# A change to a kernel

A Trainium2 kernel in raw Bass. Each change is traced through the code before it is run; then its result is given, and at the end why.

## The inputs

From the reference program:

~~~python
kernel_name = 'mk_vit_tower_d1_tok_img768_r4_e944db'
~~~

The reference program's inputs, by name, type and shape:

~~~text
x: float32 [64, 4, 96, 96]
L0_tok_ln1_g: float32 [4096]
L0_tok_ln1_b: float32 [4096]
L0_tok_W_proj: float32 [4096, 192]
L0_tok_b_proj: float32 [192]
L0_tok_ln2_g: float32 [192]
L0_tok_ln2_b: float32 [192]
L0_attn_theta: float32 [96]
L0_attn_W_combine: float32 [192, 96]
L0_ffn_router_w: float32 [8, 192]
L0_ffn_Wg: float32 [8, 768, 192]
L0_ffn_Wu: float32 [8, 768, 192]
L0_ffn_Wd: float32 [8, 192, 768]
~~~

## The kernel

This version passes the check below. Parts that the changes do not touch are left out, as marked.

~~~python
import math
from contextlib import ExitStack
import concourse.bass as bass
from concourse import mybir
def vit_tower(nc, x, ln1_g, ln1_b, w_proj, b_proj, ln2_g, ln2_b, theta, w_comb, router,
              w_exp, out, slot_x):
    f32 = mybir.dt.float32
    f16 = mybir.dt.float16
    bf16 = mybir.dt.bfloat16
    i32 = mybir.dt.int32
    u32 = mybir.dt.uint32
    ALU = mybir.AluOpType
    ACT = mybir.ActivationFunctionType
    AX = mybir.AxisListType.X
    TILES, P, KT, TOKX = x.shape
    TOK = TOKX - 1
    ONE_Q = TOK // 32 * 32
    D = w_proj.shape[1]
    D2 = D - P
    KD = KT * P
    SEQ = 9
    IMGS = TOK // SEQ
    SPARE = 128
    NTOK = out.shape[0] - SPARE
    LAST = NTOK - (TILES - 1) * TOK
# ... lines 26 to 29 left out
    HA = HEADS // HB
# ... lines 31 to 33 left out
    E, _, EW = w_exp.shape
    HID = 768
    W2 = 2 * HID
    BLK = 256
    STEPS = HID // BLK
    HT = BLK // P
    CHUNK = P
    MORE = (2 * NTOK - 1) // CHUNK
    CHUNKS = E + MORE
    ROW = D + (P - D2) + 2
    NP = 8
# ... lines 45 to 47 left out
    GROUPS = [(0, 2), (2, 4), (4, 5)]
    EPS = 1e-5
    BIG = 512.0
    MAGIC = 1.5 * 2.0 ** 23
# ... lines 52 to 54 left out
    RSQRT_SEED = float(0x5F1FFFF9)
    RSQRT_FIRST = 0.703952253
    RSQRT_BACK = (2.38924456, 3.0 / RSQRT_FIRST ** 2)
    RSQRT_GAIN = 0.5 * (1 + 3.2e-7) * RSQRT_FIRST ** 3
# ... lines 59 to 65 stand in the diff
        return 1.0 / (RSQRT_GAIN * times) ** 2
    def on_pool(n):
        return n < POOL_PIECES
    def splits_of(n, pool):
        return sum(on_pool(i) == pool for i in range(n + 1))
    def splits(n):
        return splits_of(n, on_pool(n))
    def spread(ap, dim, n):
        shape = list(ap.shape)
        shape[dim] = n
        return ap.broadcast_to(shape)
    ctx = ExitStack()
    with ctx:
        def sb(name, shape, dt=f32):
            return ctx.enter_context(nc.sbuf_tensor(name, shape, dt))
        def sem(name):
            return ctx.enter_context(nc.semaphore(name))
# ... lines 83 to 91 left out
        GS = 4
# ... lines 93 to 97 left out
        def carve(size, dt=f32):
            nonlocal at
            at += size
            assert at <= E * EW
            return flat[:, at - size:at].bitcast(dt)
        diff = carve(P, i32)
        part = carve(TOK, i32)
        imgd = carve(TOK, i32).rearrange("p (i r) -> p i r", i=IMGS)
        mask_f = carve(3 * TOK).rearrange("p (a t) -> p a t", a=3)
        blank = carve(ROW)
        spare_row = carve(MORE, i32)
        theta_b = carve(Q)
        e1_i = carve(E, i32)
        c_iota_i = carve(MORE * E, i32).rearrange("p (c e) -> p c e", e=E)
        home_i = carve(E, i32)
        away_i = carve(E, i32)
# ... lines 114 to 118 left out
        share = sb("share", [P, 1])
# ... lines 120 to 123 left out
        before = sb("before", [P, P], bf16)
        mask = sb("mask", [P, 2, TOK], f16)
        c_iota = sb("c_iota", [P, MORE, E])
        home = sb("home", [P, E])
        away = sb("away", [P, E])
        pow8 = sb("pow8", [P, MORE])
        e_valid = sb("e_valid", [P, TILES, E])
        row_no = sb("row_no", [P, TILES])
# ... lines 132 to 175 left out
        xs = sb("xs", [P, TILES, 2, ROW])
# ... lines 177 to 180 left out
        gexp = sb("gexp", [P, TILES])
        wsel = sb("wsel", [P, 3, TILES])
        hot = sb("hot", [P, 2, TILES, E])
        either = sb("either", [P, TILES + 1, E], bf16)
        place = sb("place", [P, TILES + 1, E])
        val = sb("val", [P, TILES, E])
        slot_val = sb("slot_val", [P, TILES, E])
        full = sb("full", [P, E])
        HALF = E // 2
        cum = sb("cum", [P, 2, HALF + E])
        base = sb("base", [P, E])
        posm = sb("posm", [P, 2, TILES, E])
        posf = sb("posf", [P, 2, TILES])
        posi = sb("posi", [P, 2, TILES], u32)
        cmp = sb("cmp", [P, MORE, E])
        cexp = sb("cexp", [P, MORE])
        word = sb("word", [P, 1])
        wordi = sb("wordi", [P, 1], i32)
        wboth = sb("wboth", [P, 3, TILES, E])
        meta = sb("meta", [P, TILES, E, 3], f16)
# ... lines 201 to 208 left out
        xc = reuse_shared(4 * ROW).rearrange("p (j w) -> p j w", j=4)
        x1h = reuse_shared(2 * CHUNK, f16).rearrange("p (j k t) -> p j k t", j=2, k=2)
        x1l = reuse_shared(CHUNK, f16).rearrange("p (j t) -> p j t", j=2)
        act = reuse_shared(2 * BLK).rearrange("p (j n) -> p j n", j=2)
        hid = reuse_shared(2 * BLK).rearrange("p (j n) -> p j n", j=2)
        hh = reuse_shared(BLK, f16).rearrange("p (j h t) -> p j h t", j=2, h=HT)
        hl = reuse_shared(BLK, bf16).rearrange("p (j h t) -> p j h t", j=2, h=HT)
# ... lines 216 to 225 left out
        BANK = 512
        ps = ctx.enter_context(nc.psum_tensor("ps", [P, 8 * BANK], f32))
        def pcol(b, off, n, rows=P):
            return ps[0:rows, b * BANK + off:b * BANK + off + n]
# ... lines 230 to 241 left out
        def scratch(g, n, off=0):
# ... lines 243 to 254 left out
        blank_out = sem("blank_out")
        pool_consts = sem("pool_consts")
# ... lines 257 to 285 left out
        xs_ready = sem("xs_ready")
# ... lines 287 to 289 left out
        xnT_done = sem("xnT_done")
        xnT_ready = sem("xnT_ready")
# ... lines 292 to 305 stand in the diff
        xh_ready = sem("xh_ready")
        xcT_ready = sem("xcT_ready")
        gu_done = sem("gu_done")
# ... lines 309 to 317 stand in the diff
        vchain = sem("vchain")
        pchain = sem("pchain")
# ... lines 320 to 325 stand in the diff
            if j >= 1:
                eng.wait_ge(sq_used_vec if vec_ssq(t) else sq_used_pool, (NG - 1) * (t // 2) + j)
# ... lines 328 to 338 left out
        def wait_split(eng, n):
            for pool in (True, False):
                if count := splits_of(n, pool):
                    eng.wait_ge(split_pool if pool else split_vec, count)
        def wait_rows(eng, c):
            d = c - E
            eng.wait_ge(xc_in[d % 4], 16 * (d // 4 + 1))
        def take_rest(eng, ops, n):
            e, j = divmod(n, NP)
            to = 2 * e * EW + j * PW
            if e < ACT_EXPERTS:
                eng.wait_ge(hi_done, n + 1)
            else:
                eng.wait_ge(high_in[e - ACT_EXPERTS], 16)
                eng.wait_ge(stage_in[n % STAGES], 16 * (n // STAGES + 1))
            ops.tensor_tensor(lo_w[:, to + EW:to + EW + PW], stage[:, n % STAGES, :], hi_w[:, to:to + PW],
                              ALU.subtract).then_inc(split_pool if on_pool(n) else split_vec, 1)
        block = ctx.enter_context(nc.Block())
        @block.sync
        def _(sp):
            def load_x(t, q):
                ks = slice(q * KT // XQ, (q + 1) * KT // XQ)
                wait_tok(sp, t - 2, q)
                sp.wait_ge(sq_ready, squared(t - 2, (q + 1) * NG // XQ - 1))
                if t < 4:
                    sp.wait_ge(sq_ready, squared(1, (q + 1) * NG // XQ - 1))
                sp.dma_start(xbuf[:, t % 2, ks, :], x[t, :, ks, :]).then_inc(x_in[t % 2][q], 16)
            def load_w(j):
                ks = slice(j * KC, (j + 1) * KC)
                sp.dma_start(wraw[:, ks, :], wsrc[:, ks, :]).then_inc(w_in[j], 16)
            def load_pieces(n0, n1):
                for n in range(n0, n1):
                    e, j = divmod(n, NP)
                    k = n % STAGES
                    if n >= STAGES:
                        sp.wait_ge(split_pool if on_pool(n - STAGES) else split_vec, splits(n - STAGES))
                    sp.dma_start(stage[:, k, :], w_exp[e, :, j * PW:(j + 1) * PW]).then_inc(stage_in[k], 16)
            sp.dma_start(gcol[:, :], ln1_g).then_inc(gain_in, 16)
            sp.dma_start(bcol[:, :], ln1_b).then_inc(bias_in, 16)
            wsrc = w_proj.rearrange("(p k) d -> p k d", p=P)
            for j in range(NW):
                ks = slice(j * KC, (j + 1) * KC)
                load_w(j)
                for t in range(2):
                    sp.dma_start(xbuf[:, t, ks, :], x[t, :, ks, :]).then_inc(first_in[t][j], 16)
            for dst, src in ((theta_b, theta), (bproj_b, b_proj), (ln2g_b, ln2_g), (ln2b_b, ln2_b)):
                sp.dma_start(dst[:, :], spread(src.rearrange("(o n) -> o n", o=1), 0, P)).then_inc(consts_in, 16)
            sp.dma_start(wcomb[:, :], w_comb).then_inc(consts_in, 16)
            sp.dma_start(rt1[:, :], router[0:P, :]).then_inc(consts_in, 16)
            sp.dma_start(rt2[:, :], router[P:D, :]).then_inc(consts_in, 16)
# ... lines 389 to 402 left out
            load_pieces(9, 11)
            load_x(4, 1)
            load_x(4, 2)
            load_pieces(11, 13)
            load_x(4, 3)
            load_pieces(13, 15)
            sp.wait_ge(pool_consts, 1)
            slots = slot_x.rearrange("(c p) w -> p c w", p=CHUNK)[:, E:CHUNKS, :]
            sp.dma_start(slots[:, :, 0:ROW], spread(blank[:, :].rearrange("p (o w) -> p o w", o=1), 1, MORE)).then_inc(blank_out, 16)
            sp.dma_start(out[NTOK:NTOK + SPARE, :], blank[0:SPARE, 0:D]).then_inc(blank_out, 16)
            load_pieces(15, 22)
            sp.wait_ge(blank_out, 32)
            sp.dma_start(slots[:, :, ROW - 2:ROW - 1].bitcast(i32), spare_row[:, :].rearrange("p (c o) -> p c o", o=1),
                         allow_slow_non_contiguous=True).then_inc(blank_out, 16)
            load_pieces(22, 44)
            sp.wait_ge(xn_ready, len(GROUPS))
            for a, n, rows in ((0, TILES - 1, TOK), (TILES - 1, 1, LAST)):
                sp.dma_start(out[a * TOK:a * TOK + n * rows, :].rearrange("(t p) d -> p t d", p=rows),
                             h1[0:rows, a:a + n, :]).then_inc(out_base, 16)
            load_pieces(44, NP * E)
            sp.wait_ge(scattered, 16 * 2 * TILES)
            for c in range(E, CHUNKS):
                d = c - E
                if d >= 4:
                    sp.wait_ge(y_out[(c - 4) % YB], 16 * ((c - 4) // YB + 1))
                sp.dma_start(xc[:, d % 4, :], slot_x[c * CHUNK:(c + 1) * CHUNK, :]).then_inc(xc_in[d % 4], 16)
            for j in range(YB):
                sp.wait_ge(y_out[j], 16 * (CHUNKS // YB))
        @block.gpsimd
        def _(pool):
            steps = [0]
            def link(ins):
                steps[0] += 1
                ins.then_inc(pchain, 1)
                pool.wait_ge(pchain, steps[0])
# ... lines 438 to 451 left out
            for b in range(HB):
                r = slice(32 * b, 32 * b + 32)
                link(g.iota(part[r, :], pattern=[[0, TOK]], base=0, channel_multiplier=1))
                link(g.iota(imgd[r, :, :], pattern=[[1, IMGS], [0, SEQ]], base=0, channel_multiplier=-1))
            g.iota(e1_i[:, :], pattern=[[1, E]], base=1, channel_multiplier=0)
            g.iota(c_iota_i[:, :, :], pattern=[[1, MORE], [0, E]], base=0, channel_multiplier=0)
            g.iota(home_i[:, :], pattern=[[CHUNK, E]], base=0, channel_multiplier=0)
            g.iota(away_i[:, :], pattern=[[-CHUNK, E]], base=(E - 1) * CHUNK, channel_multiplier=0)
            g.iota(validi[:, :], pattern=[[TOK, TILES]], base=0, channel_multiplier=1)
            g.iota(spare_row[:, :], pattern=[[0, MORE]], base=NTOK, channel_multiplier=1).then_inc(pool_consts, 1)
            pool.wait_ge(pool_consts, 1)
            def square_adds(t, j0, j1):
                acc = ssq(t)
                for j in range(j0, j1):
                    pool.wait_ge(sq_ready, squared(t, j))
# ... lines 467 to 470 left out
            def rests(n0, n1):
                for n in range(n0, n1):
                    if on_pool(n):
                        take_rest(pool, g, n)
            def low_parts(gr):
# ... lines 476 to 478 left out
                g.tensor_tensor(parts[0:TOK, t0:t1, P + P:], xs[0:TOK, t0:t1, 0, 0:P], parts[0:TOK, t0:t1, 0:P],
                                ALU.subtract).then_inc(parts_ready, 1)
# ... lines 481 to 510 left out
            pool.wait_ge(blank_out, 48)
# ... lines 512 to 515 left out
            for t in range(TILES):
                for k in range(2):
                    g.iota(xs[:, t, k, ROW - 2:ROW - 1].bitcast(i32), pattern=[[0, 1]], base=t * TOK, channel_multiplier=1)
            rests(24, 30)
            low_parts(0)
            low_parts(1)
# ... lines 522 to 578 stand in the diff
                    rows = TOK if t < TILES - 1 else LAST
                    pool.indirect_dma_start(
                        out=slot_x, out_offset=bass.IndirectOffsetOnAxis(ap=posi[0:rows, k, t:t + 1], axis=0),
                        in_=xs[0:rows, t, k, :], in_offset=None).then_inc(scattered, 16)
            def add_out(c):
                pool.wait_ge(y_ready, c + 1)
                if c < E:
                    rows = slot_row[:, c:c + 1]
                else:
                    wait_rows(pool, c)
                    rows = xc[:, (c - E) % 4, ROW - 2:ROW - 1].bitcast(u32)
                if c:
                    pool.wait_ge(y_out[(c - 1) % YB], 16 * ((c - 1) // YB + 1))
# ... lines 592 to 610 stand in the diff
            a = nc.scalar
            def squares(t, j0, j1):
                for j in range(j0, j1):
                    wait_x(sc, t, j)
                    if j == 0:
                        if t == 2:
                            sc.wait_ge(csum_ready, 1)
                        elif t > 2:
                            sc.wait_ge(ssq_done, 5 - t)
                    elif t < 2:
                        wait_added(sc, t, j - 1)
                    elif j > 2:
                        wait_added(sc, t, j - 2)
                    else:
                        wait_added(sc, j % 2 if t == 2 else t - 1, NG - 1 if t == 2 or j == 1 else NG - 2)
                    dst = ssq(t) if j == 0 else term(t, j)
                    a.activation(dst, xbuf[:, t % 2, j * GS:(j + 1) * GS, 0:TOK], ACT.Square).then_inc(sq_ready, 1)
            def high_parts(n0, n1):
                for n in range(n0, min(n1, ACT_EXPERTS * NP)):
                    e, j = divmod(n, NP)
                    to = 2 * e * EW + j * PW
                    if n == NP * 2:
                        sc.wait_ge(csum_ready, 1)
                    sc.wait_ge(stage_in[n % STAGES], 16 * (n // STAGES + 1))
                    a.copy(hi_w[:, to:to + PW], stage[:, n % STAGES, :]).then_inc(hi_done, 1)
            def cosine_of(gr):
                t0, t1 = GROUPS[gr]
                n = t1 - t0
                sc.wait_ge(angle_ready, gr + 2)
                a.activation(in_group(gr, n * Q, n * Q, TOK), in_group(gr, 0, n * Q, TOK), ACT.Sin,
                             bias=halfpi[0:TOK, 0:1], scale=-FULL_TURN).then_inc(cos_ready, 1)
            def repeat(gr, l):
                t0, t1 = GROUPS[gr]
                n = t1 - t0
                sc.wait_ge(halves_ready, 2 * gr + l + 1)
                if gr == 2 and l == 0:
                    sc.wait_ge(qT_done, 1)
# ... lines 648 to 667 left out
            def rows(g):
# ... lines 669 to 782 left out
            sc.wait_ge(gap_ready, 1)
            a.activation(gexp[0:TOK, :], gap[0:TOK, :], ACT.Exp).then_inc(gexp_ready, 1)
            table(6, ACT.Silu)
            def silu(n):
                sc.wait_ge(gu_done, n + 1)
                if n >= 2:
# ... lines 789 to 803 stand in the diff
                else:
                    wait_rows(sc, c)
                    w = xc[:, (c - E) % 4, ROW - 1:ROW]
                if c >= YB:
                    sc.wait_ge(y_out[c % YB], 16 * (c // YB))
                a.activation(yc[:, c % YB, :], pcol(Y_BANKS[c % 2], 0, D), ACT.Copy, scale=w).then_inc(y_ready, 1)
            rows_high(0)
            both_choices(1)
            for n in range(NSTEP):
                c, r = divmod(n, STEPS)
# ... lines 814 to 825 left out
        def _(dve):
            v = nc.vector
            steps = [0]
            def link(ins):
                steps[0] += 1
                ins.then_inc(vchain, 1)
                dve.wait_ge(vchain, steps[0])
            def rests(n0, n1):
                for n in range(n0, n1):
                    take_rest(dve, v, n)
            def begin(ins):
                steps[0] += 1
                ins.then_inc(vchain, 1)
                return steps[0]
            def rsqrt(t0, n, vv, w):
# ... lines 841 to 894 left out
            def square_adds(t, j0, j1):
                total = pcol(2, 0, GS * TOK).rearrange("p (k t) -> p k t", k=GS)
# ... lines 897 to 1013 left out
            def queries(g):
# ... lines 1015 to 1025 left out
                v.tensor_tensor(low, qs, high, ALU.subtract).then_inc(halves_ready, 1)
# ... lines 1027 to 1034 left out
            def normed(g0, g1):
# ... lines 1036 to 1042 left out
                normalize(g0, t0, t1, lambda t: xs[0:TOK, t, 0, 0:D], lambda t: h1[0:TOK, t, :]).then_inc(xn_ready, g1 - g0)
            def choose(g):
                t0, t1 = GROUPS[g]
                n = t1 - t0
                ts = slice(t0, t1)
                choice = in_group(g, 256, 2 * n, TOK).rearrange("p (t k) -> p t k", k=2)
                first = in_group(g, 256 + 2 * n, n * E, TOK).rearrange("p (t e) -> p t e", e=E)
# ... lines 1050 to 1055 left out
                    last = v.max_index(topi[0:TOK, t, :], top[0:TOK, t, :], logit[0:TOK, t, :])
                link(last)
                link(v.tensor_scalar(choice, topi[0:TOK, ts, 0:2], 1.0, None, ALU.add))
# ... lines 1059 to 1065 stand in the diff
            square_adds(3, 1, 4)
            queries(0)
            square_adds(3, 4, NG)
# ... lines 1069 to 1090 left out
            v.tensor_tensor(gap[0:TOK, :], top[0:TOK, :, 1], top[0:TOK, :, 0], ALU.subtract).then_inc(gap_ready, 1)
            def pick(c, val_c):
                if c >= PB:
                    dve.wait_ge(xcT_done, c - PB + 3)
                v.tensor_tensor(picks(c)[0:TOK], spread(slot1[0:TOK, :].rearrange("p (o c) -> p o c", o=1), 1, TILES),
                                spread(val_c, 2, CHUNK), ALU.is_equal).then_inc(picks_ready, 1)
            dve.wait_ge(ranks_done, 1)
            te = TILES * E
            ranks = pcol(6, 0, te).rearrange("p (t e) -> p t e", e=E)
            chosen = ps[0:TOK, 6 * BANK + te + E:6 * BANK + 2 * te + E].rearrange("p (t e) -> p t e", e=E)
# ... lines 1101 to 1121 stand in the diff
                v.tensor_tensor(x1l[:, c % 2, :], pcol(7, 0, CHUNK), x1h[:, c % 2, 0, :], ALU.subtract)
                v.tensor_tensor(x1h[D2:P, c % 2, 1, :], ps[D2:P, 7 * BANK + CHUNK:7 * BANK + 2 * CHUNK], x1h[D2:P, c % 2, 1, :],
                                ALU.subtract).then_inc(xcT_ready, 1)
            def slot_facts(c):
                dve.wait_ge(xcT_done, c + 3)
                dve.wait_ge(xcT_ready, c + 3)
                facts = pcol(7, 3 * CHUNK, 3)
                v.tensor_scalar(slot_row[:, c:c + 1], facts[:, 0:1], spare_id[:, 0:1], None, ALU.add)
                link(v.tensor_copy(slot_w[:, 1, c:c + 1], facts[:, 1:2]))
                v.scalar_tensor_tensor(slot_w[:, 0, c:c + 1], facts[:, 2:3], 1.0 / 4096, slot_w[:, 1, c:c + 1], ALU.mult, ALU.add).then_inc(meta_read, 1)
            rests(POOL_PIECES, POOL_PIECES + 2)
            rest = POOL_PIECES + 2
            for n in range(NSTEP):
                c, r = divmod(n, STEPS)
                gate(n)
                if n >= 1:
                    hidden_low(n - 1)
                if r == 1 and E <= c + 1 < CHUNKS:
                    rows_low(c + 1)
                if r == 1 and c + 2 < E:
# ... lines 1142 to 1148 stand in the diff
            hidden_low(NSTEP - 1)
        @block.tensor
        def _(pe):
            mm = nc.tensor.matmul
            tr = nc.tensor.transpose
            def embed(t, k0, k1):
                m = TOKX if t == 0 else TOK
                dst = ps[0:m, emb_at(t):emb_at(t) + D + 1]
# ... lines 1157 to 1192 left out
            def scores(t):
# ... lines 1194 to 1196 left out
                for b in range(HB):
                    r = slice(32 * b, 32 * b + 32)
                    dst = ps[0:TOK, (3 + b) * BANK:(3 + b) * BANK + HA * TOK]
# ... lines 1200 to 1279 left out
            pe.wait_ge(q_ready, len(GROUPS))
# ... lines 1281 to 1293 left out
            pe.wait_ge(either_ready, len(GROUPS))
# ... lines 1295 to 1300 left out
            def seat(c):
                for t in range(TILES):
                    rows = TOK if t < TILES - 1 else LAST
                    mm(pcol(7, 3 * CHUNK, 3), picks(c)[0:rows, t, :], meta[0:rows, t, c, :], start=t == 0, stop=t == TILES - 1)
            def turn_rows(c):
                if c:
                    pe.wait_ge(xcT_ready, c)
                if 3 <= c <= E + 2:
                    pe.wait_ge(meta_read, c - 2)
                if 0 <= c - 2 < E:
                    pe.wait_ge(meta_ready, 1)
                    seat(c - 2)
                if c < E:
                    pe.wait_ge(picks_ready, c + 1)
                    pe.wait_ge(parts_ready, len(GROUPS))
                    for part_n in range(3):
                        for t in range(TILES):
                            rows = TOK if t < TILES - 1 else LAST
                            last = mm(pcol(7, part_n * CHUNK, CHUNK), parts[0:rows, t, part_n * P:(part_n + 1) * P], picks(c)[0:rows, t, :],
                                      start=t == 0, stop=t == TILES - 1)
                    last.then_inc(xcT_done, 1)
                else:
                    wait_rows(pe, c)
                    d = c - E
                    tr(pcol(7, 0, CHUNK), xc[:, d % 4, 0:P], ident[:, :])
                    tr(pcol(7, CHUNK, CHUNK), xc[:, d % 4, P:P + CHUNK], ident[:, :]).then_inc(xcT_done, 1)
            turn_rows(0)
            keep_busy(5, 1)
            word_reg = pe.alloc_register("chunk_word")
            offs = [pe.alloc_register(f"expert_off{k}") for k in range(2)]
            TOP = 8 ** MORE - 1
            def offset(c):
                return c * 2 * EW if c < E else pe.snap(offs[c % 2], min_val=0, max_val=(E - 1) * 2 * EW)
            def part_w(which, off, col, n):
                w = hi_w if which == 0 else lo_w
                if isinstance(off, int):
                    at = off + which * EW + col
                    return w[:, at:at + n]
                return w[:, bass.ds(off + (which * EW + col), n)]
            def gate_up(n, off):
# ... lines 1341 to 1348 stand in the diff
                mm(dst, x1h[:, c % 2, 1, :], part_w(0, off, k2, 2 * BLK), start=False, stop=False)
# ... lines 1350 to 1357 stand in the diff
            def down(n, off):
# ... lines 1359 to 1364 stand in the diff
                    k = r * HT + h
                    col = 2 * W2 + k * D
                    end = k == STEPS * HT - 1
# ... lines 1368 to 1375 stand in the diff
                    if c < E:
                        wait_split(pe, NP * (c + 1) - 1)
                    if c == E:
                        pe.wait_ge(word_ready, 1)
                        pe.reg_mov(word_reg, pe.value_load(wordi[0:1, 0:1], min_val=0, max_val=TOP))
                    if c >= E:
                        w0 = pe.snap(word_reg, min_val=0, max_val=TOP)
# ... lines 1383 to 1389 stand in the diff
                if n >= 2:
                    down(n - 2, offset((n - 2) // STEPS))
            down(NSTEP - 2, offset(CHUNKS - 1))
            turn_hidden(NSTEP - 1)
            down(NSTEP - 1, offset(CHUNKS - 1))
def kernel(x, L0_tok_ln1_g, L0_tok_ln1_b, L0_tok_W_proj, L0_tok_b_proj, L0_tok_ln2_g, L0_tok_ln2_b,
# ... lines 1396 to 1399 left out
    P, PATCH, SEQ, IMGS, TILES, BLK = 128, 32, 9, 13, 5, 256
# ... lines 1401 to 1403 left out
    K = tok.shape[1]
    KT = K // P
    TOK = IMGS * SEQ
    full = np.zeros((TILES * TOK, K), tok.dtype)
    full[:B * SEQ] = tok
    full = np.concatenate([full.reshape(TILES, TOK, K), np.ones((TILES, 1, K), tok.dtype)], axis=1)
    xt = full.reshape(TILES, TOK + 1, P, KT).transpose(0, 2, 3, 1)
    Wg, Wu, Wd = (np.asarray(a) for a in (L0_ffn_Wg, L0_ffn_Wu, L0_ffn_Wd))
    E, HID, D = Wg.shape
# ... lines 1413 to 1433 left out
    args.append(nc.dram_tensor("slot_x", (chunks * P, 2 * P + 2), mybir.dt.float32, kind="Internal").ap())
# ... lines 1435 to 1437 left out
~~~

## The check

Each version is built for the chip and then run in the instruction-level simulator with its race detector on. The run must end, and the outputs must be finite and agree with the reference within bounds. A version can fail by a data race, a semaphore race, a deadlock, NaN or inf, wrong values, a read of memory that it has not written, or a refusal by the build. The simulator fills memory that was never written with NaN and refuses most reads of bytes that still belong to an earlier tile.

## Change 1, to the kernel above

~~~diff
--- before.py
+++ after.py
@@ -59,7 +59,7 @@
     EARLY = 4
     YB = 4
     PB = 4
-    POOL_PIECES = 40
+    POOL_PIECES = 38
     ACT_EXPERTS = 3
     XQ = 4
     def scaled_by(times):
@@ -292,14 +292,13 @@
         logits_done = sem("logits_done")
         gap_ready = sem("gap_ready")
         gexp_ready = sem("gexp_ready")
-        hot_ready = sem("hot_ready")
-        share_ready = sem("share_ready")
+        slots_ready = sem("slots_ready")
         either_ready = sem("either_ready")
         ranks_done = sem("ranks_done")
-        place_ready = sem("place_ready")
         meta_ready = sem("meta_ready")
         meta_read = sem("meta_read")
         word_ready = sem("word_ready")
+        ends_ready = sem("ends_ready")
         scattered = sem("scattered")
         xc_in = [sem(f"xc_in{j}") for j in range(4)]
         xcT_done = sem("xcT_done")
@@ -309,9 +308,9 @@
         act_ready = sem("act_ready")
         hid_ready = sem("hid_ready")
         hidT_done = sem("hidT_done")
+        down_step = sem("down_step")
         hh_ready = sem("hh_ready")
         hidT_ready = sem("hidT_ready")
-        down_done = sem("down_done")
         y_ready = sem("y_ready")
         y_out = [sem(f"y_out{j}") for j in range(YB)]
         out_base = sem("out_base")
@@ -320,6 +319,9 @@
         N_CONSTS = 7 * 16
         KC = KT // NW
         NSTEP = CHUNKS * STEPS
+        OWN = E * STEPS
+        def hid_at(n):
+            return pcol(4 + n % 2, 0, BLK)
         def vec_ssq(t):
             return t % 2 == 1
         def wait_added(eng, t, j):
@@ -522,57 +524,6 @@
             rests(30, 31)
             low_parts(2)
             rests(31, POOL_PIECES)
-            pool.wait_ge(hot_ready, len(GROUPS))
-            pool.wait_ge(place_ready, 1)
-            g.tensor_tensor(meta[0:TOK, :, :, 0], spread(row_no[0:TOK, :].rearrange("p (t o) -> p t o", o=1), 2, E),
-                            place[0:TOK, 0:TILES, :], ALU.subtract)
-            pool.wait_ge(share_ready, 1)
-            link(g.tensor_tensor(wsel[0:TOK, 1, :], wsel[0:TOK, 0, :], gexp[0:TOK, :], ALU.mult))
-            for k in range(2):
-                last = g.tensor_tensor(wboth[0:TOK, k], hot[0:TOK, k], spread(wsel[0:TOK, k, :].rearrange("p (t o) -> p t o", o=1), 2, E), ALU.mult)
-            link(last)
-            link(g.tensor_tensor(wboth[0:TOK, 2], wboth[0:TOK, 0], wboth[0:TOK, 1], ALU.add))
-            link(g.tensor_copy(meta[0:TOK, :, :, 1], wboth[0:TOK, 2]))
-            link(g.tensor_tensor(wboth[0:TOK, 0], wboth[0:TOK, 2], meta[0:TOK, :, :, 1], ALU.subtract))
-            g.tensor_scalar(meta[0:TOK, :, :, 2], wboth[0:TOK, 0], 4096.0, None, ALU.mult).then_inc(meta_ready, 1)
-            def over(w):
-                return spread(w.rearrange("p (o e) -> p o e", o=1), 1, TILES)
-            link(g.tensor_scalar(full[:, :], place[:, TILES, :], 1.0 / CHUNK, -1.0 / CHUNK - 0.5 + 0.5 / CHUNK, ALU.mult, ALU.add))
-            link(g.tensor_scalar(full[:, :], full[:, :], MAGIC, None, ALU.add))
-            more, ends = cum[:, 0, HALF:], cum[:, 1, HALF:]
-            link(g.tensor_scalar(base[:, :], full[:, :], MAGIC, 0.0, ALU.subtract, ALU.max))
-            link(g.tensor_copy(more, base[:, :]))
-            link(g.tensor_tensor(ends, more, cum[:, 0, HALF - 1:HALF - 1 + E], ALU.add))
-            link(g.tensor_tensor(more, ends, cum[:, 1, HALF - 2:HALF - 2 + E], ALU.add))
-            link(g.tensor_tensor(ends, more, cum[:, 0, HALF - 4:HALF - 4 + E], ALU.add))
-            g.tensor_tensor(cmp[:, :, :], c_iota[:, :, :], spread(cum[:, 1:2, HALF:], 1, MORE), ALU.subtract)
-            link(g.tensor_tensor(base[:, :], ends, base[:, :], ALU.subtract))
-            g.tensor_scalar(cmp[:, :, :], cmp[:, :, :], 0.0, None, ALU.is_ge)
-            link(g.tensor_scalar(base[:, :], base[:, :], float(CHUNK), None, ALU.mult))
-            g.tensor_tensor(cmp[:, :, 0:4], cmp[:, :, 0:4], cmp[:, :, 4:8], ALU.add)
-            link(g.tensor_tensor(base[:, :], base[:, :], away[:, :], ALU.add))
-            g.tensor_tensor(cmp[:, :, 0:2], cmp[:, :, 0:2], cmp[:, :, 2:4], ALU.add)
-            link(g.tensor_scalar(posm[0:TOK, 0], place[0:TOK, 0:TILES, :], float(CHUNK), None, ALU.is_ge))
-            g.tensor_tensor(cexp[:, :], cmp[:, :, 0], cmp[:, :, 1], ALU.add)
-            link(g.tensor_tensor(posm[0:TOK, 0], posm[0:TOK, 0], over(base[0:TOK, :]), ALU.mult))
-            g.tensor_scalar(cexp[:, :], cexp[:, :], float(E - 1), None, ALU.min)
-            link(g.tensor_tensor(posm[0:TOK, 1], place[0:TOK, 0:TILES, :], over(home[0:TOK, :]), ALU.add))
-            g.tensor_tensor(cexp[:, :], cexp[:, :], pow8[:, :], ALU.mult)
-            link(g.tensor_tensor(val[0:TOK], posm[0:TOK, 0], posm[0:TOK, 1], ALU.add))
-            g.tensor_tensor(cexp[:, 0:4], cexp[:, 0:4], cexp[:, 4:8], ALU.add)
-            for k in range(2):
-                last = g.tensor_tensor(posm[0:TOK, k], hot[0:TOK, k], val[0:TOK], ALU.mult)
-            link(last)
-            g.tensor_tensor(cexp[:, 0:2], cexp[:, 0:2], cexp[:, 2:4], ALU.add)
-            link(g.tensor_tensor(posm[0:TOK, :, :, 0:4], posm[0:TOK, :, :, 0:4], posm[0:TOK, :, :, 4:8], ALU.add))
-            g.tensor_tensor(word[:, :], cexp[:, 0:1], cexp[:, 1:2], ALU.add)
-            link(g.tensor_tensor(posm[0:TOK, :, :, 0:2], posm[0:TOK, :, :, 0:2], posm[0:TOK, :, :, 2:4], ALU.add))
-            g.tensor_copy(wordi[:, :], word[:, :]).then_inc(word_ready, 1)
-            link(g.tensor_tensor(posf[0:TOK], posm[0:TOK, :, :, 0], posm[0:TOK, :, :, 1], ALU.add))
-            link(g.tensor_copy(posi[0:TOK, :, :], posf[0:TOK, :, :]))
-            for k in range(2):
-                last = g.tensor_copy(xs[0:TOK, :, k, ROW - 1:ROW].rearrange("p t o -> p (t o)"), wsel[0:TOK, k, :])
-            link(last)
             def scatter_rows(n0, n1):
                 for n in range(n0, n1):
                     t, k = divmod(n, 2)
@@ -592,19 +543,32 @@
                 pool.indirect_dma_start(
                     out=out, out_offset=bass.IndirectOffsetOnAxis(ap=rows, axis=0),
                     in_=yc[:, c % YB, :], in_offset=None, compute_op=ALU.add).then_inc(y_out[c % YB], 16)
+            def expert_word():
+                pool.wait_ge(ends_ready, 1)
+                link(g.tensor_tensor(cmp[:, :, :], c_iota[:, :, :], spread(cum[:, 1:2, HALF:], 1, MORE), ALU.subtract))
+                link(g.tensor_scalar(cmp[:, :, :], cmp[:, :, :], 0.0, None, ALU.is_ge))
+                link(g.tensor_tensor(cmp[:, :, 0:4], cmp[:, :, 0:4], cmp[:, :, 4:8], ALU.add))
+                link(g.tensor_tensor(cmp[:, :, 0:2], cmp[:, :, 0:2], cmp[:, :, 2:4], ALU.add))
+                link(g.tensor_tensor(cexp[:, :], cmp[:, :, 0], cmp[:, :, 1], ALU.add))
+                link(g.tensor_scalar(cexp[:, :], cexp[:, :], float(E - 1), None, ALU.min))
+                link(g.tensor_tensor(cexp[:, :], cexp[:, :], pow8[:, :], ALU.mult))
+                link(g.tensor_tensor(cexp[:, 0:4], cexp[:, 0:4], cexp[:, 4:8], ALU.add))
+                link(g.tensor_tensor(cexp[:, 0:2], cexp[:, 0:2], cexp[:, 2:4], ALU.add))
+                link(g.tensor_tensor(word[:, :], cexp[:, 0:1], cexp[:, 1:2], ALU.add))
+                g.tensor_copy(wordi[:, :], word[:, :]).then_inc(word_ready, 1)
             pool.wait_ge(blank_out, 48)
-            pool.wait_ge(xs_ready, len(GROUPS))
+            pool.wait_ge(slots_ready, 1)
+            pool.wait_ge(xs_ready, 1)
+            scatter_rows(0, 4)
+            pool.wait_ge(xs_ready, 2)
+            scatter_rows(4, 8)
             pool.wait_ge(out_base, 32)
             add_out(0)
-            scatter_rows(0, 2)
+            pool.wait_ge(xs_ready, len(GROUPS))
+            scatter_rows(8, 10)
             add_out(1)
-            scatter_rows(2, 5)
-            add_out(2)
-            scatter_rows(5, 8)
-            add_out(3)
-            scatter_rows(8, 10)
-            add_out(4)
-            for c in range(5, CHUNKS):
+            expert_word()
+            for c in range(2, CHUNKS):
                 add_out(c)
         @block.scalar
         def _(sc):
@@ -789,15 +753,20 @@
                     sc.wait_ge(hid_ready, n - 1)
                 a.activation(act[:, n % 2, :], pcol(n % 3, 0, BLK), ACT.Silu).then_inc(act_ready, 1)
             def hidden_high(n):
-                sc.wait_ge(hidT_done, n + 1)
-                a.copy(hh[:, n % 2], pcol(4 + n % 2, 0, BLK).rearrange("p (h t) -> p h t", h=HT)).then_inc(hh_ready, 1)
+                if n < OWN:
+                    sc.wait_ge(hid_ready, n + 1)
+                    if n >= 2:
+                        sc.wait_ge(down_step, n - 1)
+                else:
+                    sc.wait_ge(hidT_done, n - OWN + 1)
+                a.copy(hh[:, n % 2], hid_at(n).rearrange("p (h t) -> p h t", h=HT)).then_inc(hh_ready, 1)
             def rows_high(c):
                 sc.wait_ge(xcT_done, c + 1)
                 a.copy(x1h[:, c % 2], pcol(7, 0, 2 * CHUNK).rearrange("p (k t) -> p k t", k=2)).then_inc(xh_ready, 1)
                 if c < E:
                     a.copy(x1l[:, c % 2, :], pcol(7, 2 * CHUNK, CHUNK)).then_inc(xcT_ready, 1)
             def finish(c):
-                sc.wait_ge(down_done, c + 1)
+                sc.wait_ge(down_step, (c + 1) * STEPS)
                 if c < E:
                     sc.wait_ge(meta_read, c + 1)
                     w = slot_w[:, 0, c:c + 1]
@@ -1059,7 +1028,7 @@
                 v.tensor_tensor(first, e_valid[0:TOK, ts], spread(choice[:, :, 0:1], 2, E), ALU.is_equal)
                 link(v.tensor_tensor(hot[0:TOK, 1, ts], e_valid[0:TOK, ts], spread(choice[:, :, 1:2], 2, E), ALU.is_equal))
                 v.tensor_tensor(either[0:TOK, ts, :], first, hot[0:TOK, 1, ts], ALU.add).then_inc(either_ready, 1)
-                v.tensor_copy(hot[0:TOK, 0, ts], first).then_inc(hot_ready, 1)
+                v.tensor_copy(hot[0:TOK, 0, ts], first)
             first_norm(0)
             second_norm(0)
             angles(0)
@@ -1101,21 +1070,74 @@
             dve.wait_ge(either_ready, len(GROUPS))
             link(v.scalar_tensor_tensor(chosen, ranks[0:TOK], 1.0, either[0:TOK, 0:TILES, :], ALU.add, ALU.mult))
             pick(0, chosen[:, :, 0:1])
-            v.tensor_copy(place[:, :, :].rearrange("p t e -> p (t e)"), pcol(6, 0, te + E)).then_inc(place_ready, 1)
             v.tensor_copy(slot_val[0:TOK], chosen)
             pick(1, chosen[:, :, 1:2])
             dve.wait_ge(picks_ready, 2)
             dve.wait_ge(gexp_ready, 1)
-            link(v.tensor_scalar(wsel[0:TOK, 2, :], gexp[0:TOK, :], 1.0, None, ALU.add))
-            v.reciprocal(wsel[0:TOK, 0, :], wsel[0:TOK, 2, :]).then_inc(share_ready, 1)
+            room = 6 * BANK + 128
+            def beside(n, rows=TOK):
+                nonlocal room
+                room += n
+                assert room <= 7 * BANK
+                return ps[0:rows, room - n:room]
+            def by_expert(w):
+                return w.rearrange("p (t e) -> p t e", e=E)
+            def over(w):
+                return spread(w.rearrange("p (o e) -> p o e", o=1), 1, TILES)
+            def along(w):
+                return spread(w.rearrange("p (t o) -> p t o", o=1), 2, E)
+            counts = pcol(6, te, E)
+            near, far = ranks[0:TOK], by_expert(beside(te))
+            total, share, second = beside(TILES), beside(TILES), beside(TILES)
+            both, slot = by_expert(beside(te)), by_expert(beside(te))
+            fulls, mores, ends = beside(E, P), beside(E, P), beside(E, P)
+            more_s, ends_s = cum[:, 0, HALF:], cum[:, 1, HALF:]
+            v.tensor_scalar(far, near, float(CHUNK), None, ALU.is_ge)
+            v.tensor_tensor(posm[0:TOK, 1], near, over(home[0:TOK, :]), ALU.add)
+            v.tensor_tensor(meta[0:TOK, :, :, 0], along(row_no[0:TOK, :]), near, ALU.subtract)
+            v.tensor_scalar(total, gexp[0:TOK, :], 1.0, None, ALU.add)
+            link(v.tensor_scalar(fulls, counts, 1.0 / CHUNK, -1.0 / CHUNK - 0.5 + 0.5 / CHUNK, ALU.mult, ALU.add))
+            v.reciprocal(share, total)
+            link(v.tensor_scalar(fulls, fulls, MAGIC, None, ALU.add))
+            v.tensor_tensor(second, share, gexp[0:TOK, :], ALU.mult)
+            v.tensor_scalar(base[:, :], fulls, MAGIC, 0.0, ALU.subtract, ALU.max)
+            v.tensor_scalar(mores, fulls, MAGIC, 0.0, ALU.subtract, ALU.max)
+            link(v.tensor_scalar(more_s, fulls, MAGIC, 0.0, ALU.subtract, ALU.max))
+            v.tensor_tensor(both, hot[0:TOK, 0], along(share), ALU.mult)
+            v.tensor_tensor(wboth[0:TOK, 1], hot[0:TOK, 1], along(second), ALU.mult)
+            v.tensor_copy(xs[0:TOK, :, 0, ROW - 1:ROW].rearrange("p t o -> p (t o)"), share)
+            v.tensor_copy(xs[0:TOK, :, 1, ROW - 1:ROW].rearrange("p t o -> p (t o)"), second)
+            v.tensor_tensor(ends, mores, cum[:, 0, HALF - 1:HALF - 1 + E], ALU.add)
+            link(v.tensor_tensor(ends_s, mores, cum[:, 0, HALF - 1:HALF - 1 + E], ALU.add))
+            v.tensor_tensor(both, both, wboth[0:TOK, 1], ALU.add)
+            v.tensor_tensor(mores, ends, cum[:, 1, HALF - 2:HALF - 2 + E], ALU.add)
+            link(v.tensor_tensor(more_s, ends, cum[:, 1, HALF - 2:HALF - 2 + E], ALU.add))
+            v.tensor_copy(meta[0:TOK, :, :, 1], both)
+            v.tensor_tensor(ends_s, mores, cum[:, 0, HALF - 4:HALF - 4 + E], ALU.add).then_inc(ends_ready, 1)
+            link(v.tensor_tensor(ends, mores, cum[:, 0, HALF - 4:HALF - 4 + E], ALU.add))
+            v.tensor_tensor(wboth[0:TOK, 0], both, meta[0:TOK, :, :, 1], ALU.subtract)
+            link(v.tensor_tensor(fulls, ends, base[:, :], ALU.subtract))
+            v.tensor_scalar(meta[0:TOK, :, :, 2], wboth[0:TOK, 0], 4096.0, None, ALU.mult).then_inc(meta_ready, 1)
+            link(v.scalar_tensor_tensor(base[:, :], fulls, float(CHUNK), away[:, :], ALU.mult, ALU.add))
+            link(v.tensor_tensor(far, far, over(base[0:TOK, :]), ALU.mult))
+            link(v.tensor_tensor(slot, far, posm[0:TOK, 1], ALU.add))
+            for k in range(2):
+                last = v.tensor_tensor(posm[0:TOK, k], hot[0:TOK, k], slot, ALU.mult)
+            link(last)
+            link(v.tensor_reduce(posf[0:TOK].rearrange("p k t -> p (k t)"), posm[0:TOK].rearrange("p k t e -> p (k t) e"), AX, ALU.add))
+            v.tensor_copy(posi[0:TOK, :, :], posf[0:TOK, :, :]).then_inc(slots_ready, 1)
             def gate(n):
                 dve.wait_ge(act_ready, n + 1)
-                if n >= 2:
-                    dve.wait_ge(hidT_done, n - 1)
-                v.tensor_tensor(hid[:, n % 2, :], act[:, n % 2, :], pcol(n % 3, BLK, BLK), ALU.mult).then_inc(hid_ready, 1)
+                if n >= OWN + 2:
+                    dve.wait_ge(hidT_done, n - OWN - 1)
+                elif 2 <= n < OWN:
+                    dve.wait_ge(hh_ready, n - 1)
+                    dve.wait_ge(hidT_ready, n - 1)
+                dst = hid_at(n) if n < OWN else hid[:, n % 2, :]
+                v.tensor_tensor(dst, act[:, n % 2, :], pcol(n % 3, BLK, BLK), ALU.mult).then_inc(hid_ready, 1)
             def hidden_low(n):
                 dve.wait_ge(hh_ready, n + 1)
-                v.tensor_tensor(hl[:, n % 2], pcol(4 + n % 2, 0, BLK).rearrange("p (h t) -> p h t", h=HT), hh[:, n % 2],
+                v.tensor_tensor(hl[:, n % 2], hid_at(n).rearrange("p (h t) -> p h t", h=HT), hh[:, n % 2],
                                 ALU.subtract).then_inc(hidT_ready, 1)
             def rows_low(c):
                 dve.wait_ge(xh_ready, c + 1)
@@ -1142,7 +1164,7 @@
                     pick(c + 2, slot_val[0:TOK, :, c + 2:c + 3])
                 if r == 2 and 1 <= c <= E:
                     slot_facts(c - 1)
-                for _ in range(2 if n < 3 else 1):
+                for _ in range(2 if n < 2 else 1):
                     if rest < NP * E:
                         rests(rest, rest + 1)
                         rest += 1
@@ -1341,8 +1363,18 @@
                 c, r = divmod(n, STEPS)
                 if n >= 3:
                     pe.wait_ge(hid_ready, n - 2)
+                k1, k2 = 2 * BLK * r, W2 + 2 * BLK * r
+                if c < E:
+                    for j in range(2 * HT):
+                        dst = pcol(n % 3, j * P, CHUNK)
+                        mm(dst, part_w(0, off, k1 + j * P, P), x1h[:, c % 2, 0, :], start=True, stop=False)
+                        mm(dst, part_w(1, off, k1 + j * P, P), x1h[:, c % 2, 0, :], start=False, stop=False)
+                        mm(dst, part_w(0, off, k1 + j * P, P), x1l[:, c % 2, :], start=False, stop=False)
+                        mm(dst, part_w(0, off, k2 + j * P, P), x1h[:, c % 2, 1, :], start=False, stop=False)
+                        last = mm(dst, part_w(1, off, k2 + j * P, P), x1h[:, c % 2, 1, :], start=False, stop=True)
+                    last.then_inc(gu_done, 1)
+                    return
                 dst = pcol(n % 3, 0, 2 * BLK)
-                k1, k2 = 2 * BLK * r, W2 + 2 * BLK * r
                 mm(dst, x1h[:, c % 2, 0, :], part_w(0, off, k1, 2 * BLK), start=True, stop=False)
                 mm(dst, x1h[:, c % 2, 0, :], part_w(1, off, k1, 2 * BLK), start=False, stop=False)
                 mm(dst, x1l[:, c % 2, :], part_w(0, off, k1, 2 * BLK), start=False, stop=False)
@@ -1350,8 +1382,7 @@
                 mm(dst, x1h[:, c % 2, 1, :], part_w(1, off, k2, 2 * BLK), start=False, stop=True).then_inc(gu_done, 1)
             def turn_hidden(n):
                 pe.wait_ge(hid_ready, n + 1)
-                if n >= 2:
-                    pe.wait_ge(hidT_ready, n - 1)
+                pe.wait_ge(hidT_ready, n - 1)
                 for h in range(HT):
                     last = tr(pcol(4 + n % 2, h * P, P), hid[:, n % 2, h * P:(h + 1) * P], ident[:, :])
                 last.then_inc(hidT_done, 1)
@@ -1359,6 +1390,8 @@
                 c, r = divmod(n, STEPS)
                 y = pcol(Y_BANKS[c % 2], 0, D)
                 pe.wait_ge(hidT_ready, n + 1)
+                if r == 0 and c == 1:
+                    pe.wait_ge(slots_ready, 1)
                 if r == 0 and c >= 2:
                     pe.wait_ge(y_ready, c - 1)
                 for h in range(HT):
@@ -1368,8 +1401,7 @@
                     mm(y, hh[:, n % 2, h, :], part_w(0, off, col, D), start=k == 0, stop=False)
                     mm(y, hh[:, n % 2, h, :], part_w(1, off, col, D), start=False, stop=False)
                     last = mm(y, hl[:, n % 2, h, :], part_w(0, off, col, D), start=False, stop=end)
-                if r == STEPS - 1:
-                    last.then_inc(down_done, 1)
+                last.then_inc(down_step, 1)
             for n in range(NSTEP):
                 c, r = divmod(n, STEPS)
                 if r == 0:
@@ -1383,7 +1415,7 @@
                         pe.reg_mov(offs[c % 2], ((w0 >> (3 * (c - E))) & 7) * (2 * EW))
                     pe.wait_ge(xcT_ready, c + 1)
                 gate_up(n, offset(c))
-                if n >= 1:
+                if n > OWN:
                     turn_hidden(n - 1)
                 if r == 1 and c + 1 < CHUNKS:
                     turn_rows(c + 1)
~~~

### Trace

1. The diff, hunk by hunk.
- `POOL_PIECES` 40 to 38: moves the split of weight pieces between `split_pool` and `split_vec`.
- Semaphores: `hot_ready`, `share_ready`, `place_ready`, `down_done` go; `slots_ready`, `ends_ready`, `down_step` come.
- `OWN = E * STEPS`, `hid_at(n)` = bank 4 + n%2, columns 0..255.
- Pool: routing arithmetic removed. `expert_word` added; scatters moved ahead of `add_out(0)` and `add_out(1)`.
- Scalar: `hidden_high` has two wait forms; `finish` waits on `down_step`.
- Vector: `hot[0]` copy loses its increment. Routing arithmetic runs here, in bank 6 from column 128, plus `meta`, `xs`, `posm`, `posi`.
- `gate` writes PSUM for n < OWN; `hidden_low` reads `hid_at`.
- Vector loop: `range(2 if n < 3 else 1)` becomes `range(2 if n < 2 else 1)`.
- Tensor: transposed `gate_up` for c < E, `turn_hidden` only from step OWN, `slots_ready` wait in `down`, `down_step` on each step.

2. Sizes. `cmp[:, :, 4:8]` folded to one value, and the 3-bit fields of the word, give E = 8. STEPS = 768/256 = 3, HT = 2, NP = 8, so OWN = 24 and there are NP*E = 64 pieces. te = 5*8 = 40. Bank 6: ranks 0..39, counts 40..47, chosen 48..87. From 128 on: `far` to 168, three of 5 to 183, `both` and `slot` to 263, three of 8 to 287. This is under 512, so the assert holds.

3. Operands of the new Vector block. Does any instruction take two tensor inputs from PSUM, which the Trainium skill's PSUM page says would read the second as zeros? `second` = share (PSUM) * gexp (SBUF); `ends` = mores (PSUM) + cum (SBUF); `both` + wboth; `fulls` = ends - base; base from fulls and `away`; `slot` = far + posm; posm = hot * slot. Each has one PSUM input. The outputs in bank 6 are fp32. Legal.

4. Same-engine read after write in that block. `total` is written, then `link(fulls)`, then `reciprocal(share, total)`. `share` precedes the link on `fulls + MAGIC`, then `second` reads it. `mores` and `more_s` end in a link before `ends`. `both += wboth[1]` follows the link on `ends_s`. `meta[..., 1]` is written, then `link(ends)`, then `wboth[0]` reads it. The overwrite of `ends_s` follows the link on `more_s`, whose operand was `cum[1, 2:10]`. The tail is linked operation by operation. Each pair has a link between; closed.

5. Constants `home`, `away`, `row_no` are now read by Vector. The lines that convert them are left out, so their writer's engine is unknown. `hot[0]` is written by Vector itself before `link(v.scalar_tensor_tensor(chosen...` and so is complete.

6. Bank 6 as a Y bank. `Y_BANKS` is left out. Every `down(n)` waits `hidT_ready >= n + 1`, posted by `hidden_low(n)`, which follows the whole routing block on Vector; `slots_ready` guards c = 1 as well. Either bank choice is ordered.

7. Transposed `gate_up`, c < E. For j = 0..3, dst is bank n%3 columns 128j..128j+127, lhsT is the [d, 128 hidden] weight slice, rhs is `x1h` or `x1l` [d, 128 tokens]. The five products match the old five. Four groups share a bank, each with start=True; the clear affects bits, not data, and group j is closed before j+1 starts. Columns 0..255 are gate and 256..511 up, as `silu` and `gate` read them. The product is already [hidden, (h t)], as `hh` needs. Correct.

8. Banks 4 and 5. `gate(n)`, 2 <= n < 24, waits `hh_ready >= n-1` (Scalar read of n-2 done) and `hidT_ready >= n-1` (own read done). For n = 2 both are 1; for n = 23 both are 22. `hidden_high(n)` waits `down_step >= n-1`, so `down(n-2)` has left `hh`. Handover: `turn_hidden(24)` waits `hidT_ready >= 23`, so step 22 has left bank 4. `gate(26)` waits `hidT_done >= 1`, `gate(47)` waits 22, which is steps 24..45. `finish(c)` waits 3(c+1). These counts agree.

9. Pieces on Vector. `rests(POOL_PIECES, POOL_PIECES + 2)` takes 38 and 39; `rest` = 40. The loop body is `gate(n)` first, then `hidden_low(n - 1)`, rows, pick, facts, and last the `rests(rest, rest + 1)` lines. After n = 0, rest is 42; after n = 1, 44; n = 2 now adds one: 45. From there rest = 43 + n: 57 after n = 14, 60 after n = 17, 63 after n = 20, 64 after n = 21.

10. Is that soon enough for Tensor? At r == 0, `if c < E: wait_split(pe, NP * (c + 1) - 1)` stands before `gate_up`. c = 5 (n = 15) needs 48 pieces and 57 are done before Vector's iteration 15. c = 6 (n = 18) needs 56 and 60 are done. c = 7 (n = 21) needs all 64: `splits_of(63, False)` counts pieces 38..63, which is 26. Before Vector's iteration 21 only pieces 38..62 have been taken, which is 25 increments of `split_vec`.

11. Can piece 63 be taken anyway? It comes at the end of Vector's iteration 21, behind `gate(21)`, whose first line is `dve.wait_ge(act_ready, n + 1)` = 22. The 22nd increment comes from `silu(21)`, which waits `gu_done >= 22`. That comes from the last matmul of `gate_up(21)`, which stands on the Tensor queue behind `split_vec >= 26`. So Tensor waits for piece 63, Vector waits for `act_ready`, and Scalar waits for `gu_done`. `on_pool(63)` is false with 38, so Pool never takes it. The cycle closes on every schedule.

12. Check against the passing schedule: start 42, two pieces for n = 0, 1, 2 gives 48, then 46 + n, so 64 is reached after n = 18, before n = 21. Two fewer at the start and one fewer at n = 2 cost three pieces, taking the count after n = 20 from a capped 64 (uncapped 66) to 63.

13. Remaining places. `expert_word` links every operation and is released by `ends_ready`, posted after the final `ends_s`. It stands after `add_out(1)`; Tensor needs the word only at c = 8. The scatters wait `slots_ready`, then `xs_ready` at 1, 2 and 3 for tiles 0..1, 2..3 and 4, matching GROUPS. `scattered` still reaches 160. None of this feeds piece 63.

14. Weighing. The unseen writer of `home`, `away` and `row_no` is only a possible race. The piece count is certain: the kernel is forecast to stop at the entry to chunk 7, Tensor at `split_vec >= 26` with 25 posted and Vector in `gate(21)`. The forecast is a deadlock.

Verdict before the run: it deadlocks (chance of passing: 3 in 100).

### Result

The version deadlocked.

~~~text
DeadlockException: Deadlock detected!
simulate(): machine quiescent with 5 timeline(s) still parked — deadlock:
  Core 0: ACT waits for PE, PE waits for DVE, DVE waits for ACT.
  Core 0: ACT is stuck at I-1101 (EventSemaphore, just before kernel.py:754): gu_done (Sem205) is 21 and must be >= 22. PE I-3688 (Matmult, kernel.py:1374) would add 1, but comes 20 instructions after I-3668, where PE is stuck; 26 more instructions would add to it.
  Core 0: PE is stuck at I-3668 (EventSemaphore, just before kernel.py:1370): split_vec (Sem148) is 25 and must be >= 26. DVE I-2140 (TensorTensor, kernel.py:356) would add 1, but comes 4 instructions after I-2134, where DVE is stuck.
  Core 0: DVE is stuck at I-2134 (EventSemaphore, just before kernel.py:1137): act_ready (Sem206) is 21 and must be >= 22. ACT I-1102 (Activation, kernel.py:754) would add 1, but comes 1 instruction after I-1101, where ACT is stuck; 26 more instructions would add to it.
  Core 0: SP is stuck at I-264 (DMACopy, kernel.py:430): y_out0 (Sem213) is 32 and must be >= 48. PL I-613 (DMACopy, kernel.py:543) would add 16, but comes 8 instructions after I-599, where PL is stuck; 1 more instruction would add to it.
  Core 0: PL is stuck at I-599 (EventSemaphore, just before kernel.py:543): y_ready (Sem212) is 6 and must be >= 7. ACT I-1123 (Activation, kernel.py:778) would add 1, but comes 14 instructions after I-1101, where ACT is stuck; 9 more instructions would add to it.
~~~

## Trying a fix

Steps 9 to 12 found it. PE stands at split_vec 25 of 26, the missing increment being Vector's piece 63; DVE stands in gate(21) at act_ready 21 of 22; ACT at gu_done 21 of 22. Vector must take one more piece before iteration 21.

~~~diff
--- before.py
+++ after.py
@@ -1165,5 +1165,5 @@
                 if r == 2 and 1 <= c <= E:
                     slot_facts(c - 1)
-                for _ in range(2 if n < 2 else 1):
+                for _ in range(2 if n < 3 else 1):
                     if rest < NP * E:
                         rests(rest, rest + 1)
~~~

Two pieces at n = 0, 1 and 2 make rest 46 after n = 2 and 44 + n afterwards, so it is 64 after n = 20 and all 26 Vector increments precede gate(21). The margin is exact, but it is a program order, not a matter of timing. The smaller Pool share stays. The unrun part includes the handover at step 24 and the later chunks with their use of the expert word; their printed counts agree, leaving values and races as modest risks. Chance of passing: 88 in 100.

The patched version passed the check.

The run confirms the count: all 26 Vector pieces are taken before `gate(21)`, and the steps after it end with right values and no race; it was not run on a chip. The patch cures the fault. It gives up the change's trimming of `range(2 if n < 3 else 1)` and keeps `POOL_PIECES = 38`. The margin is exactly zero pieces, so a further cut in Pool's share needs a new recount.

## Why change 1 failed

The rule, from the code: work that a consumer waits for must not stand in its queue behind a wait that can be met, directly or through other engines, only after the consumer has passed its own wait. Before the change, Pool's larger share and the third double step put Vector's last piece ahead of `gate(21)`; taking both away used up that slack.

A chip would be harmed too: the code's semaphore waits are unsatisfiable, which the Trainium skill's hang page lists as a cause of hangs (not run).

The trace in hindsight. The forecast of the trace was right. Steps 9 to 12 decide it and hold.

Step 1, "scatters moved ahead of `add_out(0)` and `add_out(1)`": only `scatter_rows(0, 4)` and `scatter_rows(4, 8)` precede `add_out(0)`; `scatter_rows(8, 10)` stands between the two, which does not bear on piece 63.

Step 4, "The tail is linked operation by operation": the two `posm` products share one link; they do not depend on each other, so its conclusion stands. Step 13, "links every operation": the last copy to `wordi` has no link, only `word_ready`.

Step 5 left open the writers of `home`, `away` and `row_no`, whose lines are left out, and step 13 rested on the left-out increments of `xs_ready`. `Y_BANKS` is left out too, but step 6 argues for either bank choice. The patched version leaves all of these as they were and passed with the race detector on, so none of them was a second fault in the check.

To carry over. When a change moves work between queues or trims how much is done per loop step, recount the work finished before each consumer's wait, up to the last deadline, and check that the remaining item does not stand behind a wait which that consumer can release only after its own wait for the item.
